# Attention, routed piecewise-linear layers and a gated delta-rule layer

A Trainium2 kernel in raw Bass, and a series of changes to it. Each change is traced through the code, then its result is given.

Each engine runs its own program inside one block, and the programs are ordered only by counting semaphores, chiefly A for the attention stage, R for the two routed stages, Z for the delta-rule stage. The Z stage first normalises and gates all 16 sequences, then runs 4 head groups by 16 sequences, with n = g * SEQS + b as the step number. In each step pe projects into eight PSUM banks, act and dve apply the convolution taps, and dve builds the unit triangular matrix LT, whose column 0 pool fills once before the loop. The 32 by 32 diagonal blocks of LT are copied into BDL and inverted by four Newton levels between pe, dve and act. The inverse then feeds a solve on each of two 128-token chunks, and pool multiplies the result by the gate into oG.

## The inputs

The reference program's inputs, by name, type and shape:

~~~text
L0_attn_a_x: float32 [16, 256, 256]
L0_attn_a_w_qkv: float32 [768, 256]
L0_attn_a_b_qkv: float32 [768]
L0_attn_a_w_out: float32 [256, 256]
L0_attn_a_b_out: float32 [256]
L0_attn_b_Wq: float32 [256, 2048]
L0_attn_b_Wk: float32 [256, 2048]
L0_attn_b_Wv: float32 [256, 2048]
L0_attn_b_Wa: float32 [256, 16]
L0_attn_b_ba: float32 [16]
L0_attn_b_Wb: float32 [256, 16]
L0_attn_b_bb: float32 [16]
L0_attn_b_Wg: float32 [256, 2048]
L0_attn_b_Wo: float32 [2048, 256]
L0_attn_b_conv_q_w: float32 [2048, 1, 4]
L0_attn_b_conv_q_b: float32 [2048]
L0_attn_b_conv_k_w: float32 [2048, 1, 4]
L0_attn_b_conv_k_b: float32 [2048]
L0_attn_b_conv_v_w: float32 [2048, 1, 4]
L0_attn_b_conv_v_b: float32 [2048]
L0_attn_b_ln_w: float32 [128]
L0_attn_b_ln_b: float32 [128]
L0_ffn_ln_gamma: float32 [256]
L0_ffn_ln_beta: float32 [256]
L0_ffn_spline_bases: float32 [64, 4, 16]
L0_ffn_spline_slopes: float32 [64, 4, 16]
L0_ffn_output_scale: float32 [64]
~~~

## The kernel

This version passes the check below. Parts that the changes do not touch are left out, as marked.

~~~python
from contextlib import ExitStack
import numpy as np
import concourse.bass as bass
from concourse import mybir
F32 = mybir.dt.float32
BF16 = mybir.dt.bfloat16
ALU = mybir.AluOpType
ACT = mybir.ActivationFunctionType
AX = mybir.AxisListType
P = 128
SEQS, SEQ, C = 16, 256, 256
TPS = SEQ // P
TILES = SEQS * TPS
CT = C // P
HEADS, HD = 16, 16
HALF = HD // 2
SLOT = 32
UNITS = 12
EPS = 1e-5
MASKED = -1e30
ROUTES, SLICE, CLUSTER, GRID = 64, 4, 8, 16
TABW = 2 * SLICE * GRID + 3
FG = 4
FSTEPS = TILES // FG
FAR = 1e30
DH, DK = 16, 128
HG = 4
GROUPS = DH // HG
TAPS = 4
BLK = 32
PROBS = HG * TPS
KAPPA2 = 1.0 / DK
KAPPA = float(DK) ** -0.5
class Chain:
    def __init__(self, eng, sem, base=0):
        self.eng, self.sem, self.base, self.n = eng, sem, base, 0
    def link(self, ins):
        self.n += 1
        ins.then_inc(self.sem, 1)
        self.eng.wait_ge(self.sem, self.base + self.n)
def program(nc, io, stop=99):
    ctx = ExitStack()
    with ctx:
        def sb(name, shape, dt=F32):
            return ctx.enter_context(nc.sbuf_tensor(name, shape, dt))
        def sem(name):
            return ctx.enter_context(nc.semaphore(name))
        bank = [ctx.enter_context(nc.psum_tensor(f"bank{i}", [P, 512], F32)) for i in range(8)]
# ... lines 49 to 57 left out
        xT_dram = nc.dram_tensor("xT_scratch", [SEQS, P, CT * SEQ], F32).ap()
        decay_dram = nc.dram_tensor("decay_scratch", [SEQS, DH, SEQ], F32).ap()
# ... lines 60 to 68 left out
        def sa(name, shape, dt=F32):
            return stack_a.enter_context(nc.sbuf_tensor(name, shape, dt))
# ... lines 71 to 95 left out
        def sf(name, shape, dt=F32):
            return stack_f.enter_context(nc.sbuf_tensor(name, shape, dt))
# ... lines 98 to 142 left out
        def sc(name, shape, dt=F32):
            return stack_c.enter_context(nc.sbuf_tensor(name, shape, dt))
# ... lines 145 to 178 left out
        LT = sc("LT", [P, TPS, HG, P])
        MT = sc("MT", [P, TPS, HG, P])
        BDL = sc("BDL", [P, TPS, HG, P])
        BDT = sc("BDT", [P, TPS, HG, P])
        BDN = sc("BDN", [P, TPS, HG, P])
        Cc = sc("Cc", [P, TPS, HG, BLK])
        Rc = sc("Rc", [P, TPS, HG, BLK])
        GT = sc("GT", [P, TPS, HG, P])
        y = sc("y", [P, HG, DK])
        r1 = sc("r1", [P, HG, DK])
        U = sc("U", [P, TPS, HG, DK])
        Uw = sc("Uw", [P, HG, DK])
        wgt = sc("wgt", [P, HG])
        S = sc("S", [P, HG, DK])
# ... lines 193 to 201 left out
        A = {k: sem("A_" + k) for k in (
            "xn", "xTp", "xT", "qkv", "rope", "v", "rotp", "qkT", "score", "shift", "exp", "pT",
            "probT", "av", "att", "attTp", "attT", "yout", "res", "var", "rstd")}
        R = {k: sem("R_" + k) for k in (
            "loaded", "var", "rs", "z", "added", "xf", "sign", "minT", "table", "pass1",
            "fix", "ohTp", "ohT", "selp", "sel", "pick0", "xs", "delta", "scat", "res", "cons")}
        Z = {k: sem("Z_" + k) for k in (
            "w", "wab", "xn", "xTp", "xT", "stored", "abp", "ab", "rows", "gamp", "gam", "cons",
            "var", "rstd",
            "wg", "xin", "abc", "proj", "tap", "conv", "silu", "gate", "vTp", "vn", "kq", "LM",
            "bdl", "t1", "X", "Rr", "Y", "Cev", "Tn", "bdn", "Gp", "Gev", "ap", "yv", "Up", "Uev",
            "Sp", "Sev", "KS", "QS", "r1", "oi", "Op", "oev", "ovar", "ors", "on", "oTp", "oT",
            "oG", "yout", "res", "dec")}
        block = ctx.enter_context(nc.Block())
        @block.sync
        def _(sp):
# ... lines 218 to 228 left out
            def routed_loads():
                row = io["slopes"].rearrange("(a r) j k -> a (r j) k", a=1)
                sp.dma_start(gam[:], io["gamma"].rearrange("(a n) -> a n", a=1).broadcast_to([P, C])).then_inc(R["loaded"], 16)
                sp.dma_start(bet[:], io["beta"].rearrange("(a n) -> a n", a=1).broadcast_to([P, C])).then_inc(R["loaded"], 16)
                sp.dma_start(sl_all[:], row.broadcast_to([P, C, GRID])).then_inc(R["loaded"], 16)
                w = SLICE * GRID
                sp.dma_start(table[:, 0:w], io["bases"].rearrange("r j k -> r (j k)")).then_inc(R["loaded"], 16)
                sp.dma_start(table[:, w:2 * w], io["slopes"].rearrange("r j k -> r (j k)")).then_inc(R["loaded"], 16)
                sp.dma_start(table[:, 2 * w:2 * w + 1], io["oscale"].rearrange("(r a) -> r a", a=1)).then_inc(R["loaded"], 16)
# ... lines 238 to 241 left out
            if stop > 2:
# ... lines 243 to 245 left out
                sp.dma_start(b_ab[:, DH:], io["bb"].rearrange("(a n) -> a n", a=1)).then_inc(Z["wab"], 16)
                sp.dma_start(b_a[:], io["ba"].rearrange("(n a) -> n a", a=1)).then_inc(Z["wab"], 16)
                sp.dma_start(ln_w[:], io["ln_w"].rearrange("(n a) -> n a", a=1)).then_inc(Z["wab"], 16)
                sp.dma_start(ln_b[:], io["ln_b"].rearrange("(n a) -> n a", a=1)).then_inc(Z["wab"], 16)
                for n, k in enumerate("qkv"):
                    sp.dma_start(conv_w[:, n], io[f"cw_{k}"]).then_inc(Z["wab"], 16)
                    sp.dma_start(conv_b[:, n], io[f"cb_{k}"]).then_inc(Z["wab"], 16)
                with sp.Fori(0, SEQS) as b:
                    sp.wait_ge(Z["xT"], 2 * b + 2)
                    sp.dma_start(xT_dram[b], cxT[:].rearrange("p k t -> p (k t)")).then_inc(Z["stored"], 16)
                    sp.wait_ge(Z["rows"], b + 1)
                    sp.dma_start(decay_dram[b], alpha_z[:]).then_inc(Z["stored"], 16)
                sp.wait_ge(Z["stored"], 32 * SEQS)
                with sp.Fori(0, GROUPS) as g:
                    sp.wait_ge(Z["yout"], SEQS * g)
                    for k, w in enumerate(("Wq", "Wk", "Wv", "Wg")):
                        sp.dma_start(w4[:, k], io[w].rearrange("(k p) n -> p k n", p=P)[:, :, bass.ds(g * HG * DK, HG * DK)]).then_inc(Z["wg"], 16)
                    sp.dma_start(w_o[:], io["Wo"].rearrange("(h p) n -> p h n", p=P)[:, bass.ds(g * HG, HG), :]).then_inc(Z["wg"], 16)
                    with sp.Fori(0, SEQS) as b:
                        n = g * SEQS + b
                        sp.wait_ge(Z["proj"], 8 * n)
                        sp.dma_start(xTb[:].rearrange("p k t -> p (k t)"), xT_dram[b]).then_inc(Z["xin"], 16)
                        sp.wait_ge(Z["dec"], n)
                        row = decay_dram.rearrange("b (g h) t -> b g (h t)", g=GROUPS)[bass.ds(b, 1), bass.ds(g, 1), :]
                        sp.dma_start(abc[:].rearrange("p h t -> p (h t)"),
                                     row.rearrange("a b n -> (a b) n").broadcast_to([P, HG * SEQ])).then_inc(Z["abc"], 16)
                sp.wait_ge(stage_done, 3)
            if stop > 3:
                routed_loads()
                sp.wait_ge(stage_done, 4)
            for g in range(4):
# ... lines 277 to 281 left out
        def _(pool):
            ch = Chain(pool, p_step)
            ch.link(pool.memset(ident[:], 0.0))
            ch.link(pool.affine_select(out=ident[:], in_=ident[:], compare_op=ALU.not_equal, fill=1.0,
                                       base=0, pattern=[[-1, P]], channel_multiplier=1))
            pool.tensor_copy(identb[:], ident[:]).then_inc(consts, 1)
            pool.memset(ones_row[:], 1.0).then_inc(consts, 1)
            pool.memset(half_neg[:], -0.5).then_inc(consts, 1)
# ... lines 290 to 302 left out
            def routed(turn):
# ... lines 304 to 307 left out
                c1.link(pool.iota(kgridi[:], [[1, GRID + 1]], base=0, channel_multiplier=0))
                pool.tensor_copy(rank[:], ranki[:]).then_inc(R["cons"], 1)
                pool.tensor_copy(kgrid[:], kgridi[:]).then_inc(R["cons"], 1)
                pool.memset(run_min[:], 2 * FAR).then_inc(R["cons"], 1)
                pool.memset(run_nmax[:], 2 * FAR).then_inc(R["cons"], 1)
                with pool.Fori(0, FSTEPS) as s:
                    n = s + FSTEPS * turn
# ... lines 315 to 328 left out
                                       xf[:, bass.ds(s * FG, FG), :].rearrange("p f (r j) -> p (f r) j", j=SLICE),
                                       oh_fix[:].rearrange("p f r -> p (f r)").unsqueeze(2).broadcast_to([P, FG * ROUTES, SLICE]),
                                       ALU.mult).then_inc(R["pick0"], 1)
            def pstep_base(turn):
                return n0 + 2 * turn
            if stop > 1:
                routed(0)
            if stop > 2:
                pool.wait_ge(stage_done, 2)
                base = n0 + 4
                cc = Chain(pool, p_step, base)
                for i in range(PROBS):
                    pool.tensor_copy(id_many[:, i], ident[:]).then_inc(Z["cons"], 1)
                for q in range(P // BLK):
                    qs = slice(q * BLK, (q + 1) * BLK)
                    pool.wait_ge(Z["cons"], PROBS + q)
                    pool.tensor_scalar(id2c[qs, :], ident[qs, q * BLK:(q + 1) * BLK], 2.0, 0.0, ALU.mult, ALU.add).then_inc(Z["cons"], 1)
                pool.wait_ge(Z["cons"], PROBS + P // BLK)
                for m in (BDL, BDT, BDN):
                    pool.memset(m[:], 0.0).then_inc(Z["cons"], 1)
                pool.tensor_copy(LT[:].rearrange("p c h t -> p (c h) t")[:, :, 0:1], id_many[:, :, 0:1]).then_inc(Z["cons"], 1)
                pool.wait_ge(Z["var"], 1)
                pool.tensor_tensor(rstd[:], rstd[:], half_neg[:], ALU.pow).then_inc(Z["rstd"], 1)
                with pool.Fori(0, GROUPS * SEQS) as n:
                    pool.wait_ge(Z["ovar"], n + 1)
                    pool.tensor_tensor(ors[:], ovar[:], half_neg[:, 0:PROBS], ALU.pow).then_inc(Z["ors"], 1)
                    for c in range(TPS):
                        pool.wait_ge(Z["oT"], 2 * n + c + 1)
                        pool.wait_ge(Z["gate"], 2 * n + 2)
                        pool.wait_ge(Z["yout"], n)
                        pool.tensor_tensor(oG[:, c], oT[:, c], gT[:, :, c * P:(c + 1) * P], ALU.mult).then_inc(Z["oG"], 1)
            if stop > 3:
                routed(1)
        @block.scalar
        def _(act):
            act.wait_ge(consts, 11)
            with act.Fori(0, SEQS) as b:
                act.wait_ge(A["xTp"], b + 1)
                act.copy(xT[:].rearrange("p k t -> p (k t)"), bank[0][:]).then_inc(A["xT"], 1)
                for j in range(TPS):
                    act.wait_ge(A["qkv"], 2 * b + 2)
                    act.copy(vx[:, j, :, 0:HD], bank[3][:, j * C:(j + 1) * C].rearrange("p (h d) -> p h d", d=HD)).then_inc(A["v"], 1)
                for m in range(4):
                    act.wait_ge(A["rotp"], 4 * b + m + 1)
                    dst = (qT, kT)[m % 2]
                    act.copy(dst[:, :, (m // 2) * P:(m // 2 + 1) * P], bank[4 + m][:].rearrange("p (g t) -> p g t", g=4)).then_inc(A["qkT"], 1)
                for u in range(UNITS + 1):
                    if u < UNITS:
                        act.wait_ge(A["shift"], UNITS * b + u + 1)
                        act.activation(prob[:, u % 2], prob[:, u % 2], ACT.Exp, scale=float(HD) ** -0.5).then_inc(A["exp"], 1)
                    if u >= 1:
                        act.wait_ge(A["pT"], UNITS * b + u)
                        if u >= 3:
                            act.wait_ge(A["av"], UNITS * b + u - 2)
                        act.copy(probT[:, (u - 1) % 2], bank[6 + (u - 1) % 2][:]).then_inc(A["probT"], 1)
                act.wait_ge(A["attTp"], b + 1)
                act.copy(attT[:].rearrange("p k t -> p (k t)"), bank[0][:]).then_inc(A["attT"], 1)
            def routed(turn):
                with act.Fori(0, FSTEPS) as s:
# ... lines 388 to 390 left out
                with act.Fori(0, FSTEPS) as s:
                    n = s + FSTEPS * turn
                    act.wait_ge(R["ohTp"], n + 1)
                    act.copy(ohT[:].rearrange("r f t -> r (f t)"), bank[0][0:ROUTES, :]).then_inc(R["ohT"], 1)
                    act.wait_ge(R["selp"], n + 1)
                    act.wait_ge(R["delta"], n)
                    for h in range(2):
                        act.copy(selr[:, 2 * h:2 * h + 2, :], bank[1 + h][:].rearrange("p (i w) -> p i w", i=2)[:, :, 0:TABW]).then_inc(R["sel"], 1)
            if stop > 1:
                routed(0)
            if stop > 2:
                act.wait_ge(Z["wab"], 16 * 13)
                with act.Fori(0, SEQS) as b:
                    act.wait_ge(Z["xTp"], b + 1)
                    act.wait_ge(Z["stored"], 32 * b)
                    for k in range(CT):
                        act.copy(cxT[:, k], bank[0][:, k * SEQ:(k + 1) * SEQ]).then_inc(Z["xT"], 1)
                    act.wait_ge(Z["abp"], 2 * b + 1)
                    act.activation(beta[:, bass.ds(2 * b, 2), :], bank[1][:, 0:2 * 2 * DH].rearrange("p (j n) -> p j n", j=2)[:, :, DH:], ACT.Sigmoid).then_inc(Z["ab"], 1)
                    act.wait_ge(Z["abp"], 2 * b + 2)
                    act.wait_ge(Z["rows"], b)
                    act.activation(alphaT[:], bank[2][0:DH, 0:SEQ], ACT.Sigmoid, bias=b_a[:]).then_inc(Z["ab"], 1)
                    act.wait_ge(Z["gamp"], b + 1)
                    act.mul(gam_q[:, bass.ds(2 * b, 2), :], bank[3][:, 0:2 * DH].rearrange("p (j n) -> p j n", j=2), KAPPA).then_inc(Z["gam"], 1)
                    act.mul(gam_k[:, bass.ds(2 * b, 2), :], bank[3][:, 2 * DH:4 * DH].rearrange("p (j n) -> p j n", j=2), -KAPPA2).then_inc(Z["gam"], 1)
                with act.Fori(0, GROUPS) as g:
                    with act.Fori(0, SEQS) as b:
                        n = g * SEQS + b
                        for kind in range(3):
                            act.wait_ge(Z["proj"], 8 * n + 2 * kind + 2)
                            act.wait_ge(Z["silu"], 3 * n)
                            for i in range(HG):
                                act.activation(acc[:, kind, i], bank[2 * kind + i // 2][:, (i % 2) * SEQ:(i % 2 + 1) * SEQ], ACT.Identity,
                                               scale=conv_w[:, kind, bass.ds(g * HG + i, 1), TAPS - 1:TAPS].rearrange("p a b -> p (a b)"),
                                               bias=conv_b[:, kind, bass.ds(g * HG + i, 1)]).then_inc(Z["tap"], 1)
                        act.wait_ge(Z["oG"], 2 * n)
                        for i in range(2):
                            act.wait_ge(Z["proj"], 8 * n + 7 + i)
                            act.activation(gT[:, 2 * i:2 * i + 2, :].rearrange("p h t -> p (h t)"), bank[6 + i][:], ACT.Sigmoid).then_inc(Z["gate"], 1)
                        for kind in range(3):
                            act.wait_ge(Z["conv"], 12 * n + 4 * kind + 4)
                            if kind < 2:
                                dst = kq[:, :, :, 1 - kind, :]
                                src = acc[:, kind].rearrange("p h (c t) -> p h c t", c=TPS)
                            else:
                                dst, src = vT[:], acc[:, kind]
                            act.activation(dst, src, ACT.Silu).then_inc(Z["silu"], 1)
                        for c in range(TPS):
                            act.wait_ge(Z["vTp"], 3 * n + c + 1)
                            act.copy(vn[:, c].rearrange("p h v -> p (h v)"), bank[4 + c][:]).then_inc(Z["vn"], 1)
                        act.wait_ge(Z["vTp"], 3 * n + 3)
                        act.copy(kn[:].rearrange("p h v -> p (h v)"), bank[6][:]).then_inc(Z["vn"], 1)
                        act.wait_ge(Z["X"], 8 * n)
                        act.wait_ge(Z["LM"], 2 * n + 2)
                        for q in range(P // BLK):
                            qs = slice(q * BLK, (q + 1) * BLK)
                            act.copy(BDL[qs, :, :, qs].rearrange("p c h t -> p (c h) t"),
                                     LT[qs, :, :, qs].rearrange("p c h t -> p (c h) t")).then_inc(Z["bdl"], 1)
                        for lev in range(4):
                            for c in range(TPS):
                                act.wait_ge(Z["Y"], 8 * n + 2 * lev + c + 1)
                                act.copy(Cc[:, c].rearrange("p h t -> p (h t)"), bank[6 + c][:, 128:256]).then_inc(Z["Cev"], 1)
                        act.wait_ge(Z["Up"], 2 * n + 1)
                        act.copy(U[:, 0].rearrange("p h v -> p (h v)"), bank[2][:]).then_inc(Z["Uev"], 1)
                        act.wait_ge(Z["Op"], 2 * n + 1)
                        act.copy(o[:, 0].rearrange("p h v -> p (h v)"), bank[5][:]).then_inc(Z["oev"], 1)
                        act.wait_ge(Z["Sp"], n + 1)
                        act.copy(S[:].rearrange("p h v -> p (h v)"), bank[3][:]).then_inc(Z["Sev"], 1)
                        act.wait_ge(Z["QS"], n + 1)
                        for i in range(HG):
                            act.activation(oi[:, i], bank[6][:, i * DK:(i + 1) * DK], ACT.Copy,
                                           scale=gam_q[:, bass.ds(2 * b + 1, 1), bass.ds(g * HG + i, 1)].rearrange("p a b -> p (a b)")).then_inc(Z["oi"], 1)
                        act.wait_ge(Z["Up"], 2 * n + 2)
                        act.copy(U[:, 1].rearrange("p h v -> p (h v)"), bank[2][:]).then_inc(Z["Uev"], 1)
                        for c in range(TPS):
                            act.wait_ge(Z["oTp"], 2 * n + c + 1)
# ... lines 467 to 471 left out
        def _(dve):
# ... lines 473 to 492 left out
            PER_A = 7
# ... lines 494 to 539 left out
            def routed(turn, base):
                dve.wait_ge(R["loaded"], 96 * (turn + 1))
                dve.wait_ge(R["cons"], 4 * (turn + 1))
                c = Chain(dve, v_step, base)
                c.link(dve.tensor_reduce(sl_sum[:], sl_all[:], AX.X, ALU.add))
# ... lines 545 to 548 left out
                PER = 26
# ... lines 550 to 666 left out
            if stop > 2:
# ... lines 668 to 670 left out
                PER_P = 4
                base_p = base
                with dve.Fori(0, SEQS) as b:
                    c = Chain(dve, v_step, base_p + PER_P * b)
                    for j in range(TPS):
                        dve.wait_ge(Z["xTp"], b)
                        dve.tensor_scalar(cxn[:, j], stream[:, bass.ds(2 * b + j, 1), :].rearrange("p a c -> p (a c)"),
                                          moments[:, bass.ds(2 * b + j, 1), 0:1].rearrange("p a c -> p (a c)"),
                                          rstd[:, bass.ds(2 * b + j, 1)], ALU.subtract, ALU.mult).then_inc(Z["xn"], 1)
                    dve.wait_ge(Z["ab"], 2 * b + 2)
                    dve.wait_ge(Z["stored"], 32 * b)
                    dve.wait_ge(Z["gamp"], b)
# ... lines 683 to 688 left out
                                    gam_row[:].rearrange("h (c t) -> h c t", c=TPS)[:, :, 0:P - 1]).then_inc(Z["rows"], 1)
                base = base_p + PER_P * SEQS
                dve.wait_ge(Z["ab"], 2 * SEQS)
                c = Chain(dve, v_step, base)
                dve.tensor_scalar(beta_k[:], beta[:], KAPPA2, None, ALU.mult)
                c.link(dve.tensor_scalar(beta_q[:], beta[:], KAPPA, None, ALU.mult))
                base = base + c.n
                dve.wait_ge(Z["cons"], PROBS + 4 + 4)
                PER_C = 12 * 3 + 2 + 40
                with dve.Fori(0, GROUPS) as g:
                    with dve.Fori(0, SEQS) as b:
                        n = g * SEQS + b
                        c = Chain(dve, v_step, base + PER_C * n)
                        for kind in range(3):
                            for i in range(HG):
                                dve.wait_ge(Z["tap"], 12 * n + 4 * kind + 2 * (i // 2) + 2)
                                pj = bank[2 * kind + i // 2][:, (i % 2) * SEQ:(i % 2 + 1) * SEQ]
                                for tap in range(1, TAPS):
                                    wcol = conv_w[:, kind, bass.ds(g * HG + i, 1), TAPS - 1 - tap:TAPS - tap].rearrange("p a b -> p (a b)")
                                    ins = dve.scalar_tensor_tensor(out=acc[:, kind, i, tap:], in0=pj[:, 0:SEQ - tap], scalar=wcol,
                                                                   in1=acc[:, kind, i, tap:], op0=ALU.mult, op1=ALU.add)
                                    if tap < TAPS - 1:
                                        c.link(ins)
                                    else:
                                        ins.then_inc(Z["conv"], 1)
                        dve.wait_ge(Z["abc"], 16 * n + 16)
                        dve.tensor_tensor_scan(dec[:].rearrange("p h t -> p (h t)"), abc[:].rearrange("p h t -> p (h t)"),
                                               id_many[:].rearrange("p n t -> p (n t)"), 0.0, ALU.mult, ALU.add).then_inc(Z["dec"], 1)
                        dve.wait_ge(Z["dec"], n + 1)
                        for tc in range(TPS):
                            dve.wait_ge(Z["kq"], 2 * n + tc + 1)
                            dve.wait_ge(Z["Gp"], 2 * n)
                            for i in range(HG):
                                src = bank[2 * tc + i // 2][:, (i % 2) * 2 * P:(i % 2 + 1) * 2 * P]
                                bk = beta_k[:, bass.ds(2 * b + tc, 1), bass.ds(g * HG + i, 1)].rearrange("p a b -> p (a b)")
                                bq = beta_q[:, bass.ds(2 * b + tc, 1), bass.ds(g * HG + i, 1)].rearrange("p a b -> p (a b)")
                                dve.scalar_tensor_tensor(out=LT[:, tc, i, 1:P], in0=src[:, 1:P], scalar=bk,
                                                         in1=dec[:, i, tc * P:tc * P + P - 1], op0=ALU.mult, op1=ALU.mult)
                                ins = dve.scalar_tensor_tensor(out=MT[:, tc, i, :], in0=src[:, P:2 * P], scalar=bq,
                                                               in1=dec[:, i, tc * P:(tc + 1) * P], op0=ALU.mult, op1=ALU.mult)
                            c.link(ins)
                            dve.tensor_tensor(LT[:, tc, :, 1:P], LT[:, tc, :, 1:P], id_many[:, 0:HG, 1:P], ALU.add).then_inc(Z["LM"], 1)
                        dve.wait_ge(Z["LM"], 2 * n + 2)
                        dve.wait_ge(Z["Up"], 2 * n)
                        for q in range(P // BLK):
                            qs = slice(q * BLK, (q + 1) * BLK)
                            qc = slice(q * BLK, (q + 1) * BLK)
                            c_ = LT[qs, :, :, qc].rearrange("p c h t -> p (c h) t")
                            ins = dve.tensor_tensor(BDT[qs, :, :, qc].rearrange("p c h t -> p (c h) t"),
                                                    id2c[qs, :].unsqueeze(1).broadcast_to([BLK, PROBS, BLK]), c_, ALU.subtract)
                            c.link(ins)
                        for q in range(P // BLK):
                            qs = slice(q * BLK, (q + 1) * BLK)
                            c.link(dve.transpose(Cc[qs].rearrange("p c h t -> p (c h) t"), BDT[qs, :, :, qs].rearrange("p c h t -> p (c h) t")))
                        dve.memset(pad[:], 0.0).then_inc(Z["t1"], 1)
                        for lev in range(4):
                            for tc in range(TPS):
                                dve.wait_ge(Z["X"], 8 * n + 2 * lev + tc + 1)
                                dve.tensor_tensor(Rc[:, tc], id2c[:].unsqueeze(1).broadcast_to([P, HG, BLK]),
                                                  bank[6 + tc][:, 0:HG * BLK].rearrange("p (h t) -> p h t", t=BLK), ALU.subtract).then_inc(Z["Rr"], 1)
                            for tc in range(TPS):
                                dve.wait_ge(Z["Cev"], 8 * n + 2 * lev + tc + 1)
                                for q in range(P // BLK):
                                    qs = slice(q * BLK, (q + 1) * BLK)
                                    ins = dve.transpose(BDT[qs, tc, :, qs], Cc[qs, tc])
                                ins.then_inc(Z["Tn"], 1)
                        for q in range(P // BLK):
                            qs = slice(q * BLK, (q + 1) * BLK)
                            ins = dve.tensor_copy(BDN[qs, :, :, qs].rearrange("p c h t -> p (c h) t"), Cc[qs].rearrange("p c h t -> p (c h) t"))
                        ins.then_inc(Z["bdn"], 1)
                        for tc in range(TPS):
                            dve.wait_ge(Z["Gp"], 2 * n + tc + 1)
                            dve.tensor_tensor(GT[:, tc], id_many[:, 0:HG], bank[tc][:].rearrange("p (h t) -> p h t", h=HG), ALU.subtract).then_inc(Z["Gev"], 1)
                        for tc in range(TPS):
                            if tc == 0:
# ... lines 764 to 811 left out
        def _(pe):
# ... lines 813 to 839 left out
                def heads_of(u):
                    r, part = u // 3, u % 3
                    return [(g, r) for g in (range(4) if part == 0 else (2 * (part - 1), 2 * (part - 1) + 1))], (0 if part == 0 else 1)
                def scores(u):
                    hs, j = heads_of(u)
                    bk = bank[4 + u % 2]
                    if u >= 2:
                        pe.wait_ge(A["shift"], UNITS * b + u - 1)
                    pe.matmul(bk[:], identb[:], (maskd if j == 0 else masko)[:].rearrange("p a s -> p (a s)"), start=True, stop=True)
                    w = (j + 1) * P
                    for m, (g, r) in enumerate(hs):
                        pr = slice(SLOT * r, SLOT * r + HD)
                        mm = pe.matmul(bk[:, m * w:(m + 1) * w], qT[pr, g, j * P:(j + 1) * P], kT[pr, g, 0:w], start=False,
                                       stop=True, skip_group_check=True)
                    mm.then_inc(A["score"], 1)
                def weigh(u):
                    pe.wait_ge(A["exp"], UNITS * b + u + 1)
                    if u >= 2:
                        pe.wait_ge(A["probT"], UNITS * b + u - 1)
                    for m in range(4):
                        mm = pe.transpose(bank[6 + u % 2][:, m * P:(m + 1) * P], prob[:, u % 2, m * P:(m + 1) * P], ident[:])
                    mm.then_inc(A["pT"], 1)
                def apply(u):
                    hs, j = heads_of(u)
                    pe.wait_ge(A["probT"], UNITS * b + u + 1)
                    if u == 0:
                        pe.wait_ge(A["v"], 2 * b + 2)
                    for m, (g, r) in enumerate(hs):
                        h = 4 * g + r
                        for st in range(j + 1):
                            mm = pe.matmul(bank[(3, 1)[j]][:, h * (HD + 1):(h + 1) * (HD + 1)],
                                           probT[:, u % 2, (m * (j + 1) + st) * P:(m * (j + 1) + st + 1) * P], vx[:, st, h, :],
                                           start=(st == 0), stop=(st == j))
                    mm.then_inc(A["av"], 1)
# ... lines 874 to 892 left out
            def routed(turn):
                pe.wait_ge(R["pass1"], turn + 1)
                for m, src in enumerate((run_min, run_nmax)):
                    for i in range(FG):
                        mm = pe.transpose(bank[3 + m][0:ROUTES, i * P:(i + 1) * P], src[:, i, :], ident[:])
                    mm.then_inc(R["minT"], 1)
                pe.wait_ge(R["table"], turn + 1)
                with pe.Fori(0, FSTEPS) as s:
                    n = s + FSTEPS * turn
                    pe.wait_ge(R["fix"], n + 1)
                    pe.transpose(bank[0][:, 0:P], ident[:], ident[:])
                    for i in range(FG):
                        mm = pe.transpose(bank[0][0:ROUTES, i * P:(i + 1) * P], oh_fix[:, i, :], ident[:])
                    mm.then_inc(R["ohTp"], 1)
                    pe.wait_ge(R["ohT"], n + 1)
# ... lines 908 to 913 left out
            if stop > 2:
                pe.wait_ge(Z["wab"], 16 * 13)
                with pe.Fori(0, SEQS) as b:
                    pe.wait_ge(Z["xn"], 2 * b + 2)
                    for k in range(CT):
                        for j in range(TPS):
                            mm = pe.transpose(bank[0][:, k * SEQ + j * P:k * SEQ + (j + 1) * P], cxn[:, j, k * P:(k + 1) * P], ident[:])
                    mm.then_inc(Z["xTp"], 1)
                    pe.wait_ge(Z["xT"], 2 * b + 2)
                    for j in range(TPS):
                        dst = bank[1][:, j * 2 * DH:(j + 1) * 2 * DH]
                        pe.matmul(dst, ones_row[:], b_ab[:], start=True, stop=False)
                        for k in range(CT):
                            mm = pe.matmul(dst, cxT[:, k, j * P:(j + 1) * P], w_ab[:, k, :], start=False, stop=(k == CT - 1))
                    mm.then_inc(Z["abp"], 1)
                    for k in range(CT):
                        mm = pe.matmul(bank[2][0:DH, 0:SEQ], w_ab[:, k, 0:DH], cxT[:, k, :], start=(k == 0), stop=(k == CT - 1))
                    mm.then_inc(Z["abp"], 1)
                    pe.wait_ge(Z["rows"], b + 1)
                    pe.wait_ge(Z["gam"], 2 * b)
                    pe.transpose(bank[3][:, 0:P], ident[:], ident[:])
                    for m, src in enumerate((gam_row, gprev_row)):
                        for j in range(TPS):
                            mm = pe.transpose(bank[3][:, (2 * m + j) * DH:(2 * m + j + 1) * DH], src[:, j * P:(j + 1) * P], ident[0:DH, 0:DH])
                    mm.then_inc(Z["gamp"], 1)
                pe.wait_ge(Z["ab"], 2 * SEQS)
                pe.wait_ge(Z["gam"], 2 * SEQS)
                with pe.Fori(0, GROUPS) as g:
                    with pe.Fori(0, SEQS) as b:
                        n = g * SEQS + b
                        pe.wait_ge(Z["wg"], 80 * g + 80)
                        pe.wait_ge(Z["xin"], 16 * n + 16)
                        pe.wait_ge(Z["res"], n)
                        for m in range(8):
                            for i in range(2):
                                h = 2 * (m % 2) + i
                                for k in range(CT):
                                    mm = pe.matmul(bank[m][:, i * SEQ:(i + 1) * SEQ], w4[:, m // 2, k, h * DK:(h + 1) * DK], xTb[:, k, :],
                                                   start=(k == 0), stop=(k == CT - 1))
                            mm.then_inc(Z["proj"], 1)
                        pe.wait_ge(Z["silu"], 3 * n + 2)
                        pe.wait_ge(Z["conv"], 12 * n + 8)
                        for c in range(TPS):
                            for i in range(HG):
                                mm = pe.matmul(bank[2 * c + i // 2][:, (i % 2) * 2 * P:(i % 2 + 1) * 2 * P], kq[:, i, c, 0, :],
                                               kq[:, i, c].rearrange("p a t -> p (a t)"), start=True, stop=True)
                            mm.then_inc(Z["kq"], 1)
                        pe.wait_ge(Z["silu"], 3 * n + 3)
                        for c in range(TPS):
                            for i in range(HG):
                                mm = pe.transpose(bank[4 + c][:, i * DK:(i + 1) * DK], vT[:, i, c * P:(c + 1) * P], ident[:])
                            mm.then_inc(Z["vTp"], 1)
                        pe.wait_ge(Z["gate"], 2 * n + 2)
                        for i in range(HG):
                            mm = pe.transpose(bank[6][:, i * DK:(i + 1) * DK], kq[:, i, 0, 0, :], ident[:])
                        mm.then_inc(Z["vTp"], 1)
                        pe.wait_ge(Z["vn"], 3 * n + 3)
                        pe.wait_ge(Z["bdl"], 4 * n + 4)
                        pe.wait_ge(Z["t1"], n + 1)
                        for lev in range(4):
                            for c in range(TPS):
                                if lev:
                                    pe.wait_ge(Z["Cev"], 8 * n + 2 * lev - 1 + c)
                                for i in range(HG):
                                    mm = pe.matmul(bank[6 + c][:, i * BLK:(i + 1) * BLK], BDL[:, c, i], Cc[:, c, i], start=True, stop=True)
                                mm.then_inc(Z["X"], 1)
                            for c in range(TPS):
# ... lines 981 to 983 left out
                                for i in range(HG):
                                    mm = pe.matmul(bank[6 + c][:, 128 + i * BLK:128 + (i + 1) * BLK], BDT[:, c, i], Rc[:, c, i], start=True, stop=True)
                                mm.then_inc(Z["Y"], 1)
                        pe.wait_ge(Z["bdn"], n + 1)
                        for c in range(TPS):
                            for i in range(HG):
                                mm = pe.matmul(bank[c][:, i * P:(i + 1) * P], BDN[:, c, i], LT[:, c, i], start=True, stop=True)
                            mm.then_inc(Z["Gp"], 1)
                        def solve(c, rhs):
                            for sw in range(3):
                                src = rhs if sw == 0 else y
                                if sw:
                                    pe.wait_ge(Z["yv"], 6 * n + 3 * c + sw)
                                for i in range(HG):
                                    mm = pe.matmul(bank[7][:, i * DK:(i + 1) * DK], GT[:, c, i], src[:, i], start=True, stop=True)
                                mm.then_inc(Z["ap"], 1)
                            pe.wait_ge(Z["yv"], 6 * n + 3 * c + 3)
                            for i in range(HG):
                                mm = pe.matmul(bank[2][:, i * DK:(i + 1) * DK], BDT[:, c, i], y[:, i], start=True, stop=True)
                            mm.then_inc(Z["Up"], 1)
# ... lines 1004 to 1039 left out
def kernel(**inputs):
# ... lines 1041 to 1060 left out
    io = {k: nc.dram_tensor(f"in_{k}", v.shape, mybir.dt.from_np(v.dtype), kind="ExternalInput").ap() for k, v in arrays.items()}
    io["out"] = nc.dram_tensor("out", [SEQS * SEQ, C], F32, kind="ExternalOutput").ap()
# ... lines 1063 to 1066 left out
~~~

## The check

Each version is built for the chip and then run in the instruction-level simulator with its race detector on. The run must end, and the outputs must be finite and agree with the reference within bounds. A version can fail by a data race (a PSUM bank conflict among them), a semaphore race, a deadlock, NaN or inf, wrong values, a read of memory that it has not written, or a refusal by the build. The simulator fills memory that was never written with NaN and refuses most reads of bytes that still belong to an earlier tile.

## Change 1, to the kernel above

~~~diff
--- before.py
+++ after.py
@@ -258,6 +258,7 @@
                 sp.wait_ge(Z["stored"], 32 * SEQS)
                 with sp.Fori(0, GROUPS) as g:
                     sp.wait_ge(Z["yout"], SEQS * g)
+                    sp.wait_ge(Z["conv"], SEQS * 12 * g)
                     for k, w in enumerate(("Wq", "Wk", "Wv", "Wg")):
                         sp.dma_start(w4[:, k], io[w].rearrange("(k p) n -> p k n", p=P)[:, :, bass.ds(g * HG * DK, HG * DK)]).then_inc(Z["wg"], 16)
                     sp.dma_start(w_o[:], io["Wo"].rearrange("(h p) n -> p h n", p=P)[:, bass.ds(g * HG, HG), :]).then_inc(Z["wg"], 16)
@@ -346,10 +347,18 @@
                 pool.wait_ge(Z["cons"], PROBS + P // BLK)
                 for m in (BDL, BDT, BDN):
                     pool.memset(m[:], 0.0).then_inc(Z["cons"], 1)
-                pool.tensor_copy(LT[:].rearrange("p c h t -> p (c h) t")[:, :, 0:1], id_many[:, :, 0:1]).then_inc(Z["cons"], 1)
+                pool.memset(LT[:, :, :, 0:1], 0.0).then_inc(Z["cons"], 1)
                 pool.wait_ge(Z["var"], 1)
                 pool.tensor_tensor(rstd[:], rstd[:], half_neg[:], ALU.pow).then_inc(Z["rstd"], 1)
                 with pool.Fori(0, GROUPS * SEQS) as n:
+                    pool.wait_ge(Z["X"], 8 * n)
+                    pool.wait_ge(Z["LM"], 2 * n + 2)
+                    for q in range(P // BLK):
+                        qs = slice(q * BLK, (q + 1) * BLK)
+                        pool.wait_ge(Z["bdl"], 4 * n + q)
+                        pool.tensor_copy(BDL[qs, :, :, q * BLK:(q + 1) * BLK].rearrange("p c h t -> p (c h) t"),
+                                         LT[qs, :, :, q * BLK:(q + 1) * BLK].rearrange("p c h t -> p (c h) t")).then_inc(Z["bdl"], 1)
+                    pool.wait_ge(Z["bdl"], 4 * n + 4)
                     pool.wait_ge(Z["ovar"], n + 1)
                     pool.tensor_tensor(ors[:], ovar[:], half_neg[:, 0:PROBS], ALU.pow).then_inc(Z["ors"], 1)
                     for c in range(TPS):
@@ -440,12 +449,6 @@
                             act.copy(vn[:, c].rearrange("p h v -> p (h v)"), bank[4 + c][:]).then_inc(Z["vn"], 1)
                         act.wait_ge(Z["vTp"], 3 * n + 3)
                         act.copy(kn[:].rearrange("p h v -> p (h v)"), bank[6][:]).then_inc(Z["vn"], 1)
-                        act.wait_ge(Z["X"], 8 * n)
-                        act.wait_ge(Z["LM"], 2 * n + 2)
-                        for q in range(P // BLK):
-                            qs = slice(q * BLK, (q + 1) * BLK)
-                            act.copy(BDL[qs, :, :, qs].rearrange("p c h t -> p (c h) t"),
-                                     LT[qs, :, :, qs].rearrange("p c h t -> p (c h) t")).then_inc(Z["bdl"], 1)
                         for lev in range(4):
                             for c in range(TPS):
                                 act.wait_ge(Z["Y"], 8 * n + 2 * lev + c + 1)
@@ -727,6 +730,9 @@
                                 ins = dve.scalar_tensor_tensor(out=MT[:, tc, i, :], in0=src[:, P:2 * P], scalar=bq,
                                                                in1=dec[:, i, tc * P:(tc + 1) * P], op0=ALU.mult, op1=ALU.mult)
                             c.link(ins)
+                            l1 = LT[:, tc].rearrange("p h t -> p (h t)")
+                            if tc == 0:
+                                pass
                             dve.tensor_tensor(LT[:, tc, :, 1:P], LT[:, tc, :, 1:P], id_many[:, 0:HG, 1:P], ALU.add).then_inc(Z["LM"], 1)
                         dve.wait_ge(Z["LM"], 2 * n + 2)
                         dve.wait_ge(Z["Up"], 2 * n)
@@ -931,7 +937,6 @@
                     mm.then_inc(Z["abp"], 1)
                     pe.wait_ge(Z["rows"], b + 1)
                     pe.wait_ge(Z["gam"], 2 * b)
-                    pe.transpose(bank[3][:, 0:P], ident[:], ident[:])
                     for m, src in enumerate((gam_row, gprev_row)):
                         for j in range(TPS):
                             mm = pe.transpose(bank[3][:, (2 * m + j) * DH:(2 * m + j + 1) * DH], src[:, j * P:(j + 1) * P], ident[0:DH, 0:DH])
@@ -939,9 +944,9 @@
                 pe.wait_ge(Z["ab"], 2 * SEQS)
                 pe.wait_ge(Z["gam"], 2 * SEQS)
                 with pe.Fori(0, GROUPS) as g:
+                    pe.wait_ge(Z["wg"], 80 * g + 80)
                     with pe.Fori(0, SEQS) as b:
                         n = g * SEQS + b
-                        pe.wait_ge(Z["wg"], 80 * g + 80)
                         pe.wait_ge(Z["xin"], 16 * n + 16)
                         pe.wait_ge(Z["res"], n)
                         for m in range(8):
~~~

The change moves the BDL copies from act to pool with chained `bdl` waits, fills LT column 0 by `memset`, drops a bank[3] transpose, hoists the `wg` wait, adds a `conv` wait and an unused view. Two things are to be checked: whether LT column 0 holds the values its readers need, and whether pool writes BDL only after the previous `X` matmuls have read it.

`ident` is the identity, so `id_many[:, :, 0:1]` carries 1.0 on partition 0 and 0.0 on the other 127. dve writes LT only at `1:P`: its products go to `LT[:, tc, i, 1:P]`, and the add of `id_many[:, 0:HG, 1:P]` leaves column 0 alone. Column 0 is therefore pool's one fill for all 64 steps, and `pool.memset(LT[:, :, :, 0:1], 0.0)` puts 0 on the diagonal entry where the unit triangle needs 1.

BDL takes that 0 in block q = 0. dve starts the inverse there at 2 - 0 = 2 through `id2c`. Each level multiplies the entry by 2 minus its product with 0, so four levels carry it through 4, 8 and 16 to 32. With 1 on the diagonal it starts at 1 and stays 1.

For BDL's order, pe makes 4 * 2 = 8 `X` increments a step and pool waits for `8 * n`. Only pool adds to `bdl`, so its waits follow its own count. That place holds, and the solve computes with a wrong inverse.

Verdict: it gives wrong values.

Result: the version gave wrong values.

~~~text
output 0 (16, 256, 256): relative error 1.094e-01 (under 2e-2 is asked for); farthest at (8, 197, 194): 22.519258499145508 for -13.334341049194336
~~~

## Change 2, to the kernel above

~~~diff
--- before.py
+++ after.py
@@ -258,6 +258,7 @@
                 sp.wait_ge(Z["stored"], 32 * SEQS)
                 with sp.Fori(0, GROUPS) as g:
                     sp.wait_ge(Z["yout"], SEQS * g)
+                    sp.wait_ge(Z["conv"], SEQS * 12 * g)
                     for k, w in enumerate(("Wq", "Wk", "Wv", "Wg")):
                         sp.dma_start(w4[:, k], io[w].rearrange("(k p) n -> p k n", p=P)[:, :, bass.ds(g * HG * DK, HG * DK)]).then_inc(Z["wg"], 16)
                     sp.dma_start(w_o[:], io["Wo"].rearrange("(h p) n -> p h n", p=P)[:, bass.ds(g * HG, HG), :]).then_inc(Z["wg"], 16)
@@ -350,6 +351,12 @@
                 pool.wait_ge(Z["var"], 1)
                 pool.tensor_tensor(rstd[:], rstd[:], half_neg[:], ALU.pow).then_inc(Z["rstd"], 1)
                 with pool.Fori(0, GROUPS * SEQS) as n:
+                    pool.wait_ge(Z["X"], 8 * n)
+                    pool.wait_ge(Z["LM"], 2 * n + 2)
+                    for q in range(P // BLK):
+                        qs = slice(q * BLK, (q + 1) * BLK)
+                        pool.tensor_copy(BDL[qs, :, :, q * BLK:(q + 1) * BLK].rearrange("p c h t -> p (c h) t"),
+                                         LT[qs, :, :, q * BLK:(q + 1) * BLK].rearrange("p c h t -> p (c h) t")).then_inc(Z["bdl"], 1)
                     pool.wait_ge(Z["ovar"], n + 1)
                     pool.tensor_tensor(ors[:], ovar[:], half_neg[:, 0:PROBS], ALU.pow).then_inc(Z["ors"], 1)
                     for c in range(TPS):
@@ -440,12 +447,6 @@
                             act.copy(vn[:, c].rearrange("p h v -> p (h v)"), bank[4 + c][:]).then_inc(Z["vn"], 1)
                         act.wait_ge(Z["vTp"], 3 * n + 3)
                         act.copy(kn[:].rearrange("p h v -> p (h v)"), bank[6][:]).then_inc(Z["vn"], 1)
-                        act.wait_ge(Z["X"], 8 * n)
-                        act.wait_ge(Z["LM"], 2 * n + 2)
-                        for q in range(P // BLK):
-                            qs = slice(q * BLK, (q + 1) * BLK)
-                            act.copy(BDL[qs, :, :, qs].rearrange("p c h t -> p (c h) t"),
-                                     LT[qs, :, :, qs].rearrange("p c h t -> p (c h) t")).then_inc(Z["bdl"], 1)
                         for lev in range(4):
                             for c in range(TPS):
                                 act.wait_ge(Z["Y"], 8 * n + 2 * lev + c + 1)
@@ -931,7 +932,6 @@
                     mm.then_inc(Z["abp"], 1)
                     pe.wait_ge(Z["rows"], b + 1)
                     pe.wait_ge(Z["gam"], 2 * b)
-                    pe.transpose(bank[3][:, 0:P], ident[:], ident[:])
                     for m, src in enumerate((gam_row, gprev_row)):
                         for j in range(TPS):
                             mm = pe.transpose(bank[3][:, (2 * m + j) * DH:(2 * m + j + 1) * DH], src[:, j * P:(j + 1) * P], ident[0:DH, 0:DH])
@@ -939,9 +939,9 @@
                 pe.wait_ge(Z["ab"], 2 * SEQS)
                 pe.wait_ge(Z["gam"], 2 * SEQS)
                 with pe.Fori(0, GROUPS) as g:
+                    pe.wait_ge(Z["wg"], 80 * g + 80)
                     with pe.Fori(0, SEQS) as b:
                         n = g * SEQS + b
-                        pe.wait_ge(Z["wg"], 80 * g + 80)
                         pe.wait_ge(Z["xin"], 16 * n + 16)
                         pe.wait_ge(Z["res"], n)
                         for m in range(8):
~~~

The change moves the four BDL copies from act to pool, adds a `conv` wait before the weight loads, removes a bank[3] transpose and hoists the `wg` wait out of the inner loop. Two things are to be checked: whether pool's copies fall between the `LM` writes of LT and the `X` matmuls that read BDL, and whether the remaining transposes write all that act reads from bank[3].

dve ends each half of LT with an add that increments `LM`, two per step, and pool waits for `2 * n + 2` before its first copy. pe makes 8 `X` increments a step, so pool's wait for `8 * n` puts the copies after the previous step's reads of BDL. Pool is now alone in adding to `bdl`, four per step, and pe waits for `4 * n + 4` before its first `X` matmul. dve rewrites LT only after `Gp` at `2 * n`, whose matmuls pe issues behind that `bdl` wait. The copies are enclosed on both sides.

The four remaining transposes write columns from `(2 * m + j) * DH`, 16 each: columns 0 to 63 on all 128 partitions. act reads `bank[3][:, 0:2 * DH]` and `bank[3][:, 2 * DH:4 * DH]`, the same 64 columns, so all it reads is written.

`conv` grows by 12 a step and reaches `SEQS * 12 * g` after g groups. `wg` grows by 5 * 16 = 80 a group, so one wait covers the group's 16 steps.

Verdict: it passes the check.

Result: the version passed the check.

## Change 3, on top of change 2

~~~diff
--- before.py
+++ after.py
@@ -355,8 +355,10 @@
                     pool.wait_ge(Z["LM"], 2 * n + 2)
                     for q in range(P // BLK):
                         qs = slice(q * BLK, (q + 1) * BLK)
+                        pool.wait_ge(Z["bdl"], 4 * n + q)
                         pool.tensor_copy(BDL[qs, :, :, q * BLK:(q + 1) * BLK].rearrange("p c h t -> p (c h) t"),
                                          LT[qs, :, :, q * BLK:(q + 1) * BLK].rearrange("p c h t -> p (c h) t")).then_inc(Z["bdl"], 1)
+                    pool.wait_ge(Z["bdl"], 4 * n + 4)
                     pool.wait_ge(Z["ovar"], n + 1)
                     pool.tensor_tensor(ors[:], ovar[:], half_neg[:, 0:PROBS], ALU.pow).then_inc(Z["ors"], 1)
                     for c in range(TPS):
@@ -702,7 +704,7 @@
                         c = Chain(dve, v_step, base + PER_C * n)
                         for kind in range(3):
                             for i in range(HG):
-                                dve.wait_ge(Z["tap"], 12 * n + 4 * kind + 2 * (i // 2) + 2)
+                                dve.wait_ge(Z["tap"], 12 * n + 4 * kind + i + 1)
                                 pj = bank[2 * kind + i // 2][:, (i % 2) * SEQ:(i % 2 + 1) * SEQ]
                                 for tap in range(1, TAPS):
                                     wcol = conv_w[:, kind, bass.ds(g * HG + i, 1), TAPS - 1 - tap:TAPS - tap].rearrange("p a b -> p (a b)")
~~~

The change puts a `bdl` wait before each of pool's BDL copies and one after them, and makes dve wait for one `tap` count per head instead of one per pair. Two things are to be checked: whether each `bdl` wait is reached by pool's own increments, and whether act and dve are kept from conflicting accesses to acc and to the bank that two heads share.

Only pool adds to `bdl`, one per copy and four per step. Before copy q of step n it has issued 4 * n + q copies, so `pool.wait_ge(Z["bdl"], 4 * n + q)` asks for its own earlier work, and after the fourth copy the total comes to 4 * n + 4. No wait asks for more than has been issued, so each is reached.

act's Identity activation for head i writes `acc[:, kind, i]` and adds one to `tap`. dve touches that head's part of acc only after `12 * n + 4 * kind + i + 1`, so acc is ordered. The bank is shared: heads 0 and 1 of kind 0 lie in bank[0], columns 0 to 255 and 256 to 511.

At i = 0 dve goes on after one increment and reads columns 0 to 254. act's second activation reads columns 256 to 511, and its increment is awaited only at i = 1. The Trainium skill's PSUM page states that ScalarE and VectorE reads of one bank and quadrant collide even at disjoint columns. These two reads are unordered on all 128 partitions.

Verdict: it fails with a data race.

Result: the version failed with a data race.

~~~text
PsumBankConflict: PSUM bank conflict (core 0): DVE READ(bank0) and the earlier Activation READ(bank0) both use PSUM bank 0, partitions 0-31, and nothing orders them: the earlier instruction is Activation instruction #642 and engine DVE is only synchronized with Activation instructions through #641. Two engines may not access one 2048-byte PSUM bank within the same 32-partition quadrant at the same time, reads included and whether or not their bytes overlap (here partitions 0-127 on Activation and 0-127 on DVE): the bank is one single-ported RAM per partition and the hardware does not arbitrate. On trn2 the NEFF runs to completion and NRT reports TRAINIUM_NC_ERROR_TYPE_PSUM_COLLISION (NRT_EXEC_COMPLETED_WITH_ERR, code 1004), a colliding read can return corrupted data and a colliding Activation or DVE write is mostly dropped; measured for every pairing of a PE write, an Activation read or write and a DVE read or write in one block, clean across quadrants and across banks. Order the two with a semaphore wait, or put them on different banks. (neuron-cc's scheduler fences such pairs, in a pass concourse does not run; Tile serializes the accesses to each PSUM bank.)
[cut]
~~~

## Change 4, on top of change 2

~~~diff
--- before.py
+++ after.py
@@ -347,7 +347,7 @@
                 pool.wait_ge(Z["cons"], PROBS + P // BLK)
                 for m in (BDL, BDT, BDN):
                     pool.memset(m[:], 0.0).then_inc(Z["cons"], 1)
-                pool.tensor_copy(LT[:].rearrange("p c h t -> p (c h) t")[:, :, 0:1], id_many[:, :, 0:1]).then_inc(Z["cons"], 1)
+                pool.memset(LT[:, :, :, 0:1], 0.0).then_inc(Z["cons"], 1)
                 pool.wait_ge(Z["var"], 1)
                 pool.tensor_tensor(rstd[:], rstd[:], half_neg[:], ALU.pow).then_inc(Z["rstd"], 1)
                 with pool.Fori(0, GROUPS * SEQS) as n:
@@ -355,8 +355,10 @@
                     pool.wait_ge(Z["LM"], 2 * n + 2)
                     for q in range(P // BLK):
                         qs = slice(q * BLK, (q + 1) * BLK)
+                        pool.wait_ge(Z["bdl"], 4 * n + q)
                         pool.tensor_copy(BDL[qs, :, :, q * BLK:(q + 1) * BLK].rearrange("p c h t -> p (c h) t"),
                                          LT[qs, :, :, q * BLK:(q + 1) * BLK].rearrange("p c h t -> p (c h) t")).then_inc(Z["bdl"], 1)
+                    pool.wait_ge(Z["bdl"], 4 * n + 4)
                     pool.wait_ge(Z["ovar"], n + 1)
                     pool.tensor_tensor(ors[:], ovar[:], half_neg[:, 0:PROBS], ALU.pow).then_inc(Z["ors"], 1)
                     for c in range(TPS):
@@ -702,7 +704,7 @@
                         c = Chain(dve, v_step, base + PER_C * n)
                         for kind in range(3):
                             for i in range(HG):
-                                dve.wait_ge(Z["tap"], 12 * n + 4 * kind + 2 * (i // 2) + 2)
+                                dve.wait_ge(Z["tap"], 12 * n + 4 * kind + i + 1)
                                 pj = bank[2 * kind + i // 2][:, (i % 2) * SEQ:(i % 2 + 1) * SEQ]
                                 for tap in range(1, TAPS):
                                     wcol = conv_w[:, kind, bass.ds(g * HG + i, 1), TAPS - 1 - tap:TAPS - tap].rearrange("p a b -> p (a b)")
@@ -728,6 +730,9 @@
                                 ins = dve.scalar_tensor_tensor(out=MT[:, tc, i, :], in0=src[:, P:2 * P], scalar=bq,
                                                                in1=dec[:, i, tc * P:(tc + 1) * P], op0=ALU.mult, op1=ALU.mult)
                             c.link(ins)
+                            l1 = LT[:, tc].rearrange("p h t -> p (h t)")
+                            if tc == 0:
+                                pass
                             dve.tensor_tensor(LT[:, tc, :, 1:P], LT[:, tc, :, 1:P], id_many[:, 0:HG, 1:P], ALU.add).then_inc(Z["LM"], 1)
                         dve.wait_ge(Z["LM"], 2 * n + 2)
                         dve.wait_ge(Z["Up"], 2 * n)
@@ -936,8 +941,6 @@
                         for j in range(TPS):
                             mm = pe.transpose(bank[3][:, (2 * m + j) * DH:(2 * m + j + 1) * DH], src[:, j * P:(j + 1) * P], ident[0:DH, 0:DH])
                     mm.then_inc(Z["gamp"], 1)
-                pe.wait_ge(Z["ab"], 2 * SEQS)
-                pe.wait_ge(Z["gam"], 2 * SEQS)
                 with pe.Fori(0, GROUPS) as g:
                     pe.wait_ge(Z["wg"], 80 * g + 80)
                     with pe.Fori(0, SEQS) as b:
~~~

The change fills LT column 0 by `memset`, chains pool's BDL copies on `bdl`, waits on `tap` per head, adds an unused view, and removes pe's `ab` and `gam` waits before the group loop. Two things are to be checked: whether act has finished reading bank[1] to bank[3] before the projections overwrite them, and whether LT column 0 holds the values its readers need.

act reads bank[1] and bank[2] with the Sigmoids that add to `ab`. dve waits for `ab` at `2 * b + 2` before its `rows` increment, and pe waits for `rows` at `b + 1`, so those reads are behind pe. bank[3] is read by the two `act.mul` after `gamp`. pe's last wait on `gam`, at b = 15, asks for 30, and the muls of b = 15 make 31 and 32.

Then pe waits only for `wg`, `xin` and `res` at 0. sp's loads follow `stored`, which rests on `xT` and `rows`, not on the `gam` increments of b = 15. At m = 3 pe writes bank[3] columns 0 to 255, unordered against act's last reads of columns 0 to 63, a collision by the Trainium skill's PSUM page.

LT column 0, written by pool alone, gets 0 on partition 0 where the unit diagonal needs 1; that shows only in the compared output. The per-head `tap` wait lets dve read a bank act still reads, but it needs a `tap` that act issues after those muls, while pe runs m = 0 to 3 without a wait.

Verdict: it fails with a data race.

Result: the version failed with a data race.

~~~text
PsumBankConflict: PSUM bank conflict (core 0): PE WRITE(bank3) and the earlier Activation READ(bank3) both use PSUM bank 3, partitions 0-31, and nothing orders them: the earlier instruction is Activation instruction #640 and engine PE is only synchronized with Activation instructions through #638. Two engines may not access one 2048-byte PSUM bank within the same 32-partition quadrant at the same time, reads included and whether or not their bytes overlap (here partitions 0-127 on Activation and 0-127 on PE): the bank is one single-ported RAM per partition and the hardware does not arbitrate. On trn2 the NEFF runs to completion and NRT reports TRAINIUM_NC_ERROR_TYPE_PSUM_COLLISION (NRT_EXEC_COMPLETED_WITH_ERR, code 1004), a colliding read can return corrupted data and a colliding Activation or DVE write is mostly dropped; measured for every pairing of a PE write, an Activation read or write and a DVE read or write in one block, clean across quadrants and across banks. Order the two with a semaphore wait, or put them on different banks. (neuron-cc's scheduler fences such pairs, in a pass concourse does not run; Tile serializes the accesses to each PSUM bank.)
[cut]
~~~

## Change 5, on top of change 2

~~~diff
--- before.py
+++ after.py
@@ -258,7 +258,6 @@
                 sp.wait_ge(Z["stored"], 32 * SEQS)
                 with sp.Fori(0, GROUPS) as g:
                     sp.wait_ge(Z["yout"], SEQS * g)
-                    sp.wait_ge(Z["conv"], SEQS * 12 * g)
                     for k, w in enumerate(("Wq", "Wk", "Wv", "Wg")):
                         sp.dma_start(w4[:, k], io[w].rearrange("(k p) n -> p k n", p=P)[:, :, bass.ds(g * HG * DK, HG * DK)]).then_inc(Z["wg"], 16)
                     sp.dma_start(w_o[:], io["Wo"].rearrange("(h p) n -> p h n", p=P)[:, bass.ds(g * HG, HG), :]).then_inc(Z["wg"], 16)
@@ -355,8 +354,10 @@
                     pool.wait_ge(Z["LM"], 2 * n + 2)
                     for q in range(P // BLK):
                         qs = slice(q * BLK, (q + 1) * BLK)
+                        pool.wait_ge(Z["bdl"], 4 * n + q)
                         pool.tensor_copy(BDL[qs, :, :, q * BLK:(q + 1) * BLK].rearrange("p c h t -> p (c h) t"),
                                          LT[qs, :, :, q * BLK:(q + 1) * BLK].rearrange("p c h t -> p (c h) t")).then_inc(Z["bdl"], 1)
+                    pool.wait_ge(Z["bdl"], 4 * n + 4)
                     pool.wait_ge(Z["ovar"], n + 1)
                     pool.tensor_tensor(ors[:], ovar[:], half_neg[:, 0:PROBS], ALU.pow).then_inc(Z["ors"], 1)
                     for c in range(TPS):
@@ -728,6 +729,9 @@
                                 ins = dve.scalar_tensor_tensor(out=MT[:, tc, i, :], in0=src[:, P:2 * P], scalar=bq,
                                                                in1=dec[:, i, tc * P:(tc + 1) * P], op0=ALU.mult, op1=ALU.mult)
                             c.link(ins)
+                            l1 = LT[:, tc].rearrange("p h t -> p (h t)")
+                            if tc == 0:
+                                pass
                             dve.tensor_tensor(LT[:, tc, :, 1:P], LT[:, tc, :, 1:P], id_many[:, 0:HG, 1:P], ALU.add).then_inc(Z["LM"], 1)
                         dve.wait_ge(Z["LM"], 2 * n + 2)
                         dve.wait_ge(Z["Up"], 2 * n)
@@ -932,6 +936,7 @@
                     mm.then_inc(Z["abp"], 1)
                     pe.wait_ge(Z["rows"], b + 1)
                     pe.wait_ge(Z["gam"], 2 * b)
+                    pe.transpose(bank[3][:, 0:P], ident[:], ident[:])
                     for m, src in enumerate((gam_row, gprev_row)):
                         for j in range(TPS):
                             mm = pe.transpose(bank[3][:, (2 * m + j) * DH:(2 * m + j + 1) * DH], src[:, j * P:(j + 1) * P], ident[0:DH, 0:DH])
@@ -939,9 +944,9 @@
                 pe.wait_ge(Z["ab"], 2 * SEQS)
                 pe.wait_ge(Z["gam"], 2 * SEQS)
                 with pe.Fori(0, GROUPS) as g:
-                    pe.wait_ge(Z["wg"], 80 * g + 80)
                     with pe.Fori(0, SEQS) as b:
                         n = g * SEQS + b
+                        pe.wait_ge(Z["wg"], 80 * g + 80)
                         pe.wait_ge(Z["xin"], 16 * n + 16)
                         pe.wait_ge(Z["res"], n)
                         for m in range(8):
~~~

The change removes sp's `conv` wait, chains pool's BDL copies on `bdl`, adds an unused view, restores the bank[3] transpose and returns the `wg` wait to the inner loop. Two things are to be checked: whether `yout` at SEQS * g orders the reload of w4 and w_o after their last reads, and whether each `bdl` wait is met by the increments pool has made.

sp's group loads write w4 and w_o. w4 is read by eight projections a step. act's second `gate` increment follows `proj` at 8 * n + 8, pool makes oG behind `gate` at `2 * n + 2`, and `pool.wait_ge(Z["yout"], n)` guards the overwriting of oG, so `yout` counts steps whose oG is used up. At `SEQS * g` it stands behind all projections of the earlier groups, and w_o stays under the same line. The removed `conv` count comes from dve's taps, which read banks, conv_w and acc, none of them written by these loads. It also followed only `proj` at 8 * n + 6 of the last step. The reload is ordered without it.

Pool alone adds to `bdl`, four per step. Before copy q it has issued 4 * n + q, after the fourth 4 * n + 4, so every wait is met.

The extra transpose writes columns 0 to 127 of bank[3] behind `gam` at `2 * b`, and the four after it overwrite the 64 columns act reads. `wg` still gains 80 a group, and the unused view emits nothing.

Verdict: it passes the check.

Result: the version passed the check.
